# A change to a kernel

A Trainium2 kernel in raw Bass. Each change is traced through the code before it is run; then its result is given, and at the end why.

## The inputs

The reference program's inputs, by name, type and shape:

~~~text
L0_attn_inputs: float32 [32, 256, 128]
L0_attn_Wq: float32 [128, 64]
L0_attn_Wk: float32 [128, 64]
L0_attn_Wg1: float32 [128, 16]
L0_attn_Wg2: float32 [16, 64]
L0_attn_Wv: float32 [128, 128]
L0_attn_Wg: float32 [128, 128]
L0_attn_bg: float32 [128]
L0_attn_Wo: float32 [128, 128]
L0_ffn_router_w: float32 [8, 128]
L0_ffn_w1: float32 [8, 128, 256]
L0_ffn_w2: float32 [8, 256, 128]
~~~

## The kernel

This version passes the check below.

~~~python
from contextlib import ExitStack
import concourse.bass as bass
from concourse import mybir
ALU = mybir.AluOpType
ACT = mybir.ActivationFunctionType
AX_X = mybir.AxisListType.X
F32 = mybir.dt.float32
F16 = mybir.dt.float16
U32 = mybir.dt.uint32
P = 128
TILES = 4
TOK = TILES * P
HEADS, DK, DV = 16, 4, 8
KW = HEADS * DK
SW = HEADS * DK * DV
EXPERTS = 8
FH = 2
GATE_NORM = 16.0
EPS = 1e-5
CQ, CK, CG, CR, CV, CO, CW = 0, 64, 128, 192, 200, 328, 456
def gla_moe_kernel(nc, x, Wq, Wk, Wg1, Wg2, Wv, Wg, bg, Wo, router_w, w1, w2, out):
    blocks = x.shape[0] * x.shape[1] // TOK
    assert blocks % 2 == 0 and blocks >= 8
    xb = x.rearrange("(n s) (c p) d -> n p (s c) d", s=2, p=P)
    ob = out.rearrange("(n s) (c p) d -> n p (s c) d", s=2, p=P)
    with ExitStack() as ctx:
        def sb(name, shape, dt=F32):
            return ctx.enter_context(nc.sbuf_tensor(name, shape, dt))
        def sem(name):
            return ctx.enter_context(nc.semaphore(name))
        def ps(name):
            return ctx.enter_context(nc.psum_tensor(name, [P, 512], F32))
        h_ps = [ps(f"h_ps{i}") for i in range(4)]
        y_ps = [ps(f"y_ps{i}") for i in range(2)]
        state_ps = ps("state_ps")
        misc_ps = ps("misc_ps")
        wall = sb("wall", [P, CW])
        wall_hi, wall_lo = sb("wall_hi", [P, CW], F16), sb("wall_lo", [P, CW], F16)
        w1_raw, w2_raw = sb("w1_raw", [P, EXPERTS, 256]), sb("w2_raw", [P, EXPERTS, FH, P])
        w1_hi, w1_lo = sb("w1_hi", [P, EXPERTS, 256], F16), sb("w1_lo", [P, EXPERTS, 256], F16)
        w2_hi, w2_lo = sb("w2_hi", [P, EXPERTS, FH, P], F16), sb("w2_lo", [P, EXPERTS, FH, P], F16)
        wo = sb("wo", [P, P])
        wg1_in, wg2_in, router_in = sb("wg1_in", [P, 16]), sb("wg2_in", [16, KW]), sb("router_in", [EXPERTS, P])
        wg1_t = sb("wg1_t", [16, P])
        vmean = sb("vmean", [P, HEADS])
        bg_row, ones_row, bias = sb("bg_row", [1, P]), sb("ones_row", [1, P]), sb("bias", [P, P])
        ident, tri, first_half = sb("ident", [P, P]), sb("tri", [P, P]), sb("first_half", [P, P])
        second_half, last_row, decay_sum = sb("second_half", [P, P]), sb("last_row", [P, P]), sb("decay_sum", [P, P])
        expert_no = sb("expert_no", [P, TILES, EXPERTS])
        minus_half = sb("minus_half", [P, TILES * HEADS])
        x_in = [sb(f"x_in{i}", [P, TILES, P]) for i in range(2)]
        x_res = [sb(f"x_res{i}", [P, TILES, P]) for i in range(2)]
        y_out = [sb(f"y_out{i}", [P, TILES, P]) for i in range(2)]
        acc = [sb(f"acc{i}", [P, TILES, P]) for i in range(2)]
        attn = [sb(f"attn{i}", [P, TOK]) for i in range(2)]
        xt_hi = [sb(f"xt_hi{i}", [P, TOK], F16) for i in range(2)]
        xt_lo = [sb(f"xt_lo{i}", [P, TOK], F16) for i in range(2)]
        proj = [sb(f"proj{i}", [P, TILES, CW]) for i in range(2)]
        q_dec, k_dec, carry_dec = sb("q_dec", [P, TILES, KW]), sb("k_dec", [P, TILES, KW]), sb("carry_dec", [P, 2, KW])
        mix = [sb(f"mix{i}", [P, TILES, EXPERTS]) for i in range(2)]
        stats, moments = sb("stats", [P, TILES, 6]), sb("moments", [P, TILES, 2])
        var_eps, rstd = sb("var_eps", [P, TILES]), sb("rstd", [P, TILES])
        xn = sb("xn", [P, TILES, P])
        kg_neg, kg_exp, kg_ln, log_g = (sb(n, [P, TILES, KW]) for n in ("kg_neg", "kg_exp", "kg_ln", "log_g"))
        e_pos, e_neg = sb("e_pos", [P, TILES, KW]), sb("e_neg", [P, TILES, KW])
        top, top_no = sb("top", [P, TILES, 8]), sb("top_no", [P, TILES, 8], U32)
        top_nof, gap, gap_t = sb("top_nof", [P, TILES, 8]), sb("gap", [P, TILES]), sb("gap_t", [P, TILES])
        p1, p2 = sb("p1", [P, TILES]), sb("p2", [P, TILES])
        pick1, pick2 = sb("pick1", [P, TILES, EXPERTS]), sb("pick2", [P, TILES, EXPERTS])
        kv = [sb(f"kv{i}", [P, SW]) for i in range(4)]
        carry = [sb(f"carry{i}", [P, SW]) for i in range(2)]
        qs = [sb(f"qs{i}", [P, SW]) for i in range(2)]
        o, o_sq = sb("o", [P, TILES, P]), sb("o_sq", [P, TILES, P])
        o_var, o_r = sb("o_var", [P, TILES * HEADS]), sb("o_r", [P, TILES * HEADS])
        o_ve, o_ln = sb("o_ve", [P, TILES * HEADS]), sb("o_ln", [P, TILES * HEADS])
        gate_in, gate_t, gate = (sb(n, [P, TILES, P]) for n in ("gate_in", "gate_t", "gate"))
        o_n, go = sb("o_n", [P, TILES, P]), sb("go", [P, TILES, P])
        go_t = sb("go_t", [P, TOK])
        sil_t, fin1, fin2 = (sb(n, [P, TOK]) for n in ("sil_t", "fin1", "fin2"))
        h_act = [[sb(f"h_act{i}{f}", [P, TOK]) for f in range(FH)] for i in range(2)]
        h_hi = [[sb(f"h_hi{i}{f}", [P, TOK], F16) for f in range(FH)] for i in range(4)]
        h_lo = [[sb(f"h_lo{i}{f}", [P, TOK], F16) for f in range(FH)] for i in range(4)]
        w_small, w_moe, consts, ones_made = sem("w_small"), sem("w_moe"), sem("consts"), sem("ones_made")
        wprep, wprep_pe, split_done = sem("wprep"), sem("wprep_pe"), sem("split_done")
        dve_past = sem("dve_past")
        x_loaded = [sem(f"x_loaded{i}") for i in range(2)]
        res_loaded = [sem(f"res_loaded{i}") for i in range(2)]
        stored = [sem(f"stored{i}") for i in range(2)]
        ln_step, rstd_done, xn_done = sem("ln_step"), sem("rstd_done"), sem("xn_done")
        xt_turned, xt_hi_done, xt_lo_done = sem("xt_turned"), sem("xt_hi_done"), sem("xt_lo_done")
        proj_done, proj_copied = sem("proj_done"), sem("proj_copied")
        router_step, gap_done, gap_t_done, mix_done = sem("router_step"), sem("gap_done"), sem("gap_t_done"), sem("mix_done")
        kg_neg_done, kg_exp_done, kg_ln_done, log_g_done = (
            sem("kg_neg_done"), sem("kg_exp_done"), sem("kg_ln_done"), sem("log_g_done"))
        decay_done, e_done, q_done, k_done = sem("decay_done"), sem("e_done"), sem("q_done"), sem("k_done")
        kv_done, state_done, carry_done = sem("kv_done"), sem("state_done"), sem("carry_done")
        qs_done, o_done, o_sq_done, o_var_done, o_ve_done, o_ln_done, o_r_done = (
            sem("qs_done"), sem("o_done"), sem("o_sq_done"), sem("o_var_done"), sem("o_ve_done"), sem("o_ln_done"),
            sem("o_r_done"))
        gate_in_done, gate_t_done, gate_done, o_n_done, go_done = (
            sem("gate_in_done"), sem("gate_t_done"), sem("gate_done"), sem("o_n_done"), sem("go_done"))
        go_turned, go_t_done, wo_done, attn_done = sem("go_turned"), sem("go_t_done"), sem("wo_done"), sem("attn_done")
        up_done, gelu_done = sem("up_done"), sem("gelu_done")
        lo_done = [sem(f"lo_done{f}") for f in range(FH)]
        down_done, added = sem("down_done"), sem("added")
        sil_done, fin1_done, fin2_done, out_done = sem("sil_done"), sem("fin1_done"), sem("fin2_done"), sem("out_done")
        STATE_SLOTS = (0, 2, 4, 5)
        def wait(eng, s, value):
            if not isinstance(value, int) or value > 0:
                eng.wait_ge(s, value)
        def phases(eng, phase):
            def run(pair, k, least, most):
                def at(d):
                    i = k + d
                    return (2 * pair + i, pair + i // 2, i % 2) if least <= d <= most else None
                phase(at)
            run(0, -2, 2, 2)
            run(0, -1, 1, 2)
            run(0, 0, 0, 2)
            run(0, 1, -1, 2)
            run(0, 2, -2, 2)
            with eng.Fori(1, blocks // 2 - 2) as pair:
                run(pair, 1, -2, 2)
                run(pair, 2, -2, 2)
            run(0, blocks - 3, -2, 2)
            run(0, blocks - 2, -2, 1)
            run(0, blocks - 1, -2, 0)
            run(0, blocks, -2, -1)
            run(0, blocks + 1, -2, -2)
        block = ctx.enter_context(nc.Block())
        @block.sync
        def _(sp):
            sp.dma_start(x_in[0][:, :, :], xb[0]).then_inc(x_loaded[0], 16)
            for dst, src in ((wall[:, CQ:CQ + KW], Wq), (wall[:, CK:CK + KW], Wk), (wall[:, CV:CV + P], Wv),
                             (wall[:, CO:CO + P], Wg), (wg1_in[:, :], Wg1), (wg2_in[:, :], Wg2),
                             (router_in[:, :], router_w), (wo[:, :], Wo),
                             (bg_row[:, :], bg.rearrange("(a n) -> a n", a=1))):
                sp.dma_start(dst, src).then_inc(w_small, 16)
            sp.dma_start(w1_raw[:, :, :], w1.rearrange("e d f -> d e f")).then_inc(w_moe, 16)
            sp.dma_start(w2_raw[:, :, :, :], w2.rearrange("e (h p) d -> p e h d", p=P)).then_inc(w_moe, 16)
            def phase(at):
                if at(2) and not (isinstance(at(2)[0], int) and at(2)[0] == 0):
                    n, half, par = at(2)
                    wait(sp, xn_done, n - 1)
                    sp.dma_start(x_in[par][:, :, :], xb[n]).then_inc(x_loaded[par], 16)
                if at(-1):
                    m, mh, mp = at(-1)
                    wait(sp, out_done, m - 1)
                    sp.dma_start(x_res[mp][:, :, :], xb[m]).then_inc(res_loaded[mp], 16)
                if at(-2):
                    b, bh, bp = at(-2)
                    wait(sp, out_done, b + 1)
                    sp.dma_start(ob[b], y_out[bp][:, :, :]).then_inc(stored[bp], 16)
            phases(sp, phase)
            sp.wait_ge(stored[0], 16 * (blocks // 2))
            sp.wait_ge(stored[1], 16 * (blocks // 2))
        @block.gpsimd
        def _(pool):
            pool.memset(ones_row[:, :], 1.0).then_inc(ones_made, 1)
            made = 0
            for m, v in ((ident, 0.0), (tri, 1.0), (first_half, 1.0), (second_half, 1.0), (last_row, 1.0),
                         (carry[0], 0.0), (carry[1], 0.0), (minus_half, -0.5)):
                pool.memset(m[:, :], v).then_inc(consts, 1)
                made += 1
            for e in range(EXPERTS):
                pool.memset(expert_no[:, :, e:e + 1], float(e)).then_inc(consts, 1)
                made += 1
            pool.wait_ge(consts, made)
            for m, op, base, rows, cols, fill in (
                    (ident, ALU.not_equal, 0, 1, -1, 1.0),
                    (tri, ALU.is_ge, 0, -1, 1, 0.0),
                    (first_half, ALU.is_ge, P // 2 - 1, -1, 0, 0.0),
                    (second_half, ALU.is_ge, -(P // 2), 1, 0, 0.0),
                    (last_row, ALU.is_ge, 1 - P, 1, 0, 0.0)):
                pool.affine_select(out=m[:, :], in_=m[:, :], compare_op=op, fill=fill, base=base,
                                   pattern=[[cols, P]], channel_multiplier=rows).then_inc(consts, 1)
            def outer(b, bp, j):
                if j == 0:
                    wait(pool, k_done, b + 1)
                    wait(pool, state_done, 4 * b)
                kk = k_dec[:, j, :].rearrange("p (h k a) -> p h k a", h=HEADS, a=1).broadcast_to([P, HEADS, DK, DV])
                vv = proj[bp][:, j, CV:CV + P].rearrange("p (h a v) -> p h a v", h=HEADS, a=1).broadcast_to([P, HEADS, DK, DV])
                pool.tensor_tensor(kv[j][:, :].rearrange("p (h k v) -> p h k v", h=HEADS, k=DK), kk, vv,
                                   ALU.mult).then_inc(kv_done, 1)
            def low(b, e):
                h = h_act[e % 2][1]
                wait(pool, down_done, 8 * b + e - 3)
                wait(pool, gelu_done, 16 * b + 2 * e + 2)
                pool.tensor_tensor(h_lo[e % 4][1][:, :], h[:, :], h_hi[e % 4][1][:, :],
                                   ALU.subtract).then_inc(lo_done[1], 1)
            def phase(at):
                for e in range(EXPERTS):
                    if at(2) and e == 4:
                        n, half, par = at(2)
                        wait(pool, ln_step, 3 * n + 3)
                        wait(pool, xn_done, n)
                        pool.tensor_tensor(rstd[:, :], var_eps[:, :], minus_half[:, 0:TILES],
                                           ALU.pow).then_inc(rstd_done, 1)
                    if at(0):
                        low(at(0)[0], e)
                    if at(-1) and e < 2:
                        m, mh, mp = at(-1)
                        outer(m, mp, 2 + e)
                    if at(-2) and e == 2:
                        m2, _, bp = at(-2)
                        wait(pool, attn_done, m2 + 1)
                        wait(pool, added, 8 * m2 + 8)
                        wait(pool, fin2_done, m2)
                        pool.tensor_tensor(fin1[:, :], acc[bp][:, :, :].rearrange("p t d -> p (t d)"), attn[bp][:, :],
                                           ALU.mult).then_inc(fin1_done, 1)
                    if at(0) and e == 4:
                        b, bh, bp = at(0)
                        wait(pool, gate_done, b)
                        pool.tensor_tensor(gate_in[:, :, :], proj[bp][:, :, CO:CO + P],
                                           bias[:, :].rearrange("p (a n) -> p a n", a=1).broadcast_to([P, TILES, P]),
                                           ALU.add).then_inc(gate_in_done, 1)
                    if at(0) and e == 6:
                        b, bh, bp = at(0)
                        wait(pool, e_done, 3 * b + 3)
                        wait(pool, qs_done, 4 * b)
                        pool.tensor_tensor(k_dec[:, :, :], proj[bp][:, :, CK:CK + KW], e_neg[:, :, :],
                                           ALU.mult).then_inc(k_done, 1)
                        outer(b, bp, 0)
                        pool.tensor_tensor(q_dec[:, :, :], proj[bp][:, :, CQ:CQ + KW], e_pos[:, :, :],
                                           ALU.mult).then_inc(q_done, 1)
                    if at(0) and e == 7:
                        outer(b, bp, 1)
            phases(pool, phase)
        @block.scalar
        def _(act):
            def gelu(b, e):
                for f in range(FH):
                    wait(act, up_done, 16 * b + 2 * e + f + 1)
                    wait(act, down_done, 8 * b + e - 3)
                    wait(act, lo_done[f], 8 * b + e - 1)
                    act.activation(h_hi[e % 4][f][:, :], h_ps[e % 2 * 2 + f][:, :], ACT.Gelu)
                    act.activation(h_act[e % 2][f][:, :], h_ps[e % 2 * 2 + f][:, :], ACT.Gelu).then_inc(gelu_done, 1)
            def exponentials(m, b, n):
                act.preload_act_table_set("natural_log_exp_and_others")
                if m is not None:
                    wait(act, o_ve_done, m + 1)
                    wait(act, o_r_done, m)
                    act.activation(o_ln[:, :], o_ve[:, :], ACT.Ln).then_inc(o_ln_done, 1)
                if n is not None:
                    wait(act, kg_neg_done, n + 1)
                    wait(act, kg_ln_done, n)
                    act.activation(kg_exp[:, :, :], kg_neg[:, :, :], ACT.Exp).then_inc(kg_exp_done, 1)
                if b is not None:
                    wait(act, decay_done, b + 1)
                    wait(act, q_done, b)
                    wait(act, carry_done, 2 * b)
                    dec = misc_ps[:, 0:TILES * KW].rearrange("p (t k) -> p t k", t=TILES)
                    act.activation(e_neg[:, :, :], dec, ACT.Exp, scale=-1.0 / GATE_NORM).then_inc(e_done, 1)
                    act.activation(e_pos[:, :, :], dec, ACT.Exp, scale=1.0 / GATE_NORM).then_inc(e_done, 1)
                    act.activation(carry_dec[:, :, :],
                                   misc_ps[:, TILES * KW:(TILES + 2) * KW].rearrange("p (s k) -> p s k", s=2),
                                   ACT.Exp, scale=1.0 / GATE_NORM).then_inc(e_done, 1)
                if m is not None:
                    wait(act, o_ln_done, m + 1)
                    wait(act, o_n_done, m)
                    act.activation(o_r[:, :], o_ln[:, :], ACT.Exp, scale=-0.5).then_inc(o_r_done, 1)
                if n is not None:
                    wait(act, kg_exp_done, n + 1)
                    wait(act, log_g_done, n)
                    act.activation(kg_ln[:, :, :], kg_exp[:, :, :], ACT.Ln, bias=1.0).then_inc(kg_ln_done, 1)
            def phase(at):
                for e in range(EXPERTS):
                    if at(0):
                        b = at(0)[0]
                        gelu(b, e)
                        if e == 5:
                            wait(act, gate_in_done, b + 1)
                            wait(act, gate_done, b)
                            act.activation(gate_t[:, :, :], gate_in[:, :, :], ACT.Tanh, scale=0.5).then_inc(gate_t_done, 1)
                    if at(-2):
                        m2, _, bp = at(-2)
                        if e == 0:
                            wait(act, go_turned, m2 + 1)
                            wait(act, wo_done, m2)
                            act.activation(go_t[:, :], misc_ps[:, :], ACT.Copy).then_inc(go_t_done, 1)
                        if e == 1:
                            wait(act, wo_done, m2 + 1)
                            wait(act, fin1_done, m2 - 1)
                            act.activation(attn[bp][:, :], misc_ps[:, :], ACT.Copy).then_inc(attn_done, 1)
                    if at(-1):
                        m, _, mp = at(-1)
                        if e == 3:
                            wait(act, added, 8 * m + 8)
                            wait(act, fin2_done, m)
                            act.activation(sil_t[:, :], acc[mp][:, :, :].rearrange("p t d -> p (t d)"), ACT.Tanh,
                                           scale=0.5).then_inc(sil_done, 1)
                        if e == 5:
                            wait(act, o_done, 4 * m + 4)
                            wait(act, o_var_done, m)
                            act.activation(o_sq[:, :, :], o[:, :, :], ACT.Square).then_inc(o_sq_done, 1)
                    if at(2):
                        n, half, par = at(2)
                        if e == 7:
                            wait(act, xt_turned, n + 1)
                            wait(act, up_done, 16 * (n - 1))
                            wait(act, proj_done, 4 * (n - 1))
                            act.activation(xt_hi[par][:, :], misc_ps[:, :], ACT.Copy).then_inc(xt_hi_done, 1)
                    if at(1):
                        n, half, par = at(1)
                        if e in (2, 3, 4, 5):
                            for j in (e - 2,):
                                wait(act, proj_done, 4 * n + j + 1)
                                if j == 0:
                                    wait(act, gate_in_done, n - 1)
                                    wait(act, kv_done, 4 * (n - 1))
                                    wait(act, mix_done, n - 1)
                                    wait(act, q_done, n - 1)
                                    wait(act, log_g_done, n - 1)
                                act.activation(proj[par][:, j, :], misc_ps[:, 0:CW], ACT.Copy).then_inc(proj_copied, 1)
                        if e == 7:
                            wait(act, gap_done, n + 1)
                            wait(act, router_step, 5 * n - 1)
                            act.activation(gap_t[:, :], gap[:, :], ACT.Tanh, scale=0.5).then_inc(gap_t_done, 1)
                    if e == 6:
                        exponentials(*(at(d)[0] if at(d) else None for d in (-1, 0, 1)))
            phases(act, phase)
        @block.vector
        def _(dve):
            dve.wait_ge(w_small, 16 * 9)
            dve.tensor_reduce(vmean[:, :], wall[:, CV:CV + P].rearrange("p (h v) -> p h v", v=DV), AX_X,
                              ALU.add).then_inc(wprep, 1)
            dve.tensor_scalar(wall[:, CK:CK + KW], wall[:, CK:CK + KW], DK ** -0.5, None, ALU.mult).then_inc(wprep, 1)
            dve.wait_ge(wprep_pe, 1)
            dve.tensor_copy(wg1_t[:, :], misc_ps[0:16, 0:P]).then_inc(wprep, 1)
            dve.tensor_copy(wall[:, CR:CR + EXPERTS], misc_ps[:, P:P + EXPERTS]).then_inc(wprep, 1)
            dve.tensor_copy(bias[:, :], misc_ps[:, 2 * P:3 * P]).then_inc(wprep, 1)
            dve.wait_ge(wprep, 5)
            vv = wall[:, CV:CV + P].rearrange("p (h v) -> p h v", v=DV)
            dve.scalar_tensor_tensor(out=vv, in0=vmean[:, :].rearrange("p (h a) -> p h a", a=1).broadcast_to([P, HEADS, DV]),
                                     scalar=-1.0 / DV, in1=vv, op0=ALU.mult, op1=ALU.add).then_inc(wprep, 1)
            dve.wait_ge(wprep_pe, 2)
            dve.tensor_copy(wall[:, CG:CG + KW], misc_ps[:, 3 * P:3 * P + KW]).then_inc(wprep, 1)
            dve.wait_ge(consts, 16 + 5)
            dve.tensor_tensor(decay_sum[:, :], tri[:, :], first_half[:, :], ALU.subtract).then_inc(wprep, 1)
            dve.wait_ge(wprep, 8)
            dve.tensor_copy(wall_hi[:, :], wall[:, :]).then_inc(wprep, 1)
            dve.wait_ge(wprep, 9)
            dve.tensor_tensor(wall_lo[:, :], wall[:, :], wall_hi[:, :], ALU.subtract).then_inc(split_done, 1)
            def split_moe():
                dve.wait_ge(w_moe, 32)
                dve.tensor_copy(w1_hi[:, :, :], w1_raw[:, :, :]).then_inc(wprep, 1)
                dve.tensor_copy(w2_hi[:, :, :, :], w2_raw[:, :, :, :]).then_inc(wprep, 1)
                dve.wait_ge(wprep, 11)
                dve.tensor_tensor(w1_lo[:, :, :], w1_raw[:, :, :], w1_hi[:, :, :], ALU.subtract).then_inc(split_done, 1)
                dve.tensor_tensor(w2_lo[:, :, :, :], w2_raw[:, :, :, :], w2_hi[:, :, :, :],
                                  ALU.subtract).then_inc(split_done, 1)
            def layer_norm(n, half, par):
                wait(dve, x_loaded[par], 16 * (half + 1))
                wait(dve, ln_step, 3 * n - 1)
                wait(dve, xn_done, n)
                wait(dve, rstd_done, n)
                for j in range(TILES):
                    i = dve.bn_stats(stats[:, j, :], x_in[par][:, j, :])
                i.then_inc(ln_step, 1)
                wait(dve, ln_step, 3 * n + 1)
                dve.sem_inc(dve_past, 1)
                for j in range(TILES):
                    i = dve.bn_aggr(moments[:, j, :], stats[:, j, :])
                i.then_inc(ln_step, 1)
                wait(dve, ln_step, 3 * n + 2)
                dve.tensor_scalar(var_eps[:, :], moments[:, :, 1], EPS, None, ALU.add).then_inc(ln_step, 1)
            def normalise(n, half, par):
                wait(dve, rstd_done, n + 1)
                wait(dve, xt_turned, n)
                for j in range(TILES):
                    i = dve.tensor_scalar(xn[:, j, :], x_in[par][:, j, :], moments[:, j, 0:1], rstd[:, j:j + 1],
                                          ALU.subtract, ALU.mult)
                i.then_inc(xn_done, 1)
            def x_low(n, par):
                wait(dve, xt_hi_done, n + 1)
                dve.tensor_tensor(xt_lo[par][:, :], misc_ps[:, :], xt_hi[par][:, :], ALU.subtract).then_inc(xt_lo_done, 1)
            def negative_abs(n, par):
                wait(dve, proj_copied, 4 * n + 4)
                wait(dve, kg_exp_done, n)
                kg = proj[par][:, :, CG:CG + KW]
                dve.scalar_tensor_tensor(out=kg_neg[:, :, :], in0=kg, scalar=-1.0, in1=kg, op0=ALU.mult,
                                         op1=ALU.min).then_inc(kg_neg_done, 1)
            def router(n, par):
                wait(dve, mix_done, n)
                wait(dve, gap_t_done, n)
                dve.sem_inc(dve_past, 1)
                for j in range(TILES):
                    i = dve.max(top[:, j, :], proj[par][:, j, CR:CR + EXPERTS])
                i.then_inc(router_step, 1)
                wait(dve, router_step, 5 * n + 1)
                dve.tensor_tensor(gap[:, :], top[:, :, 1], top[:, :, 0], ALU.subtract).then_inc(gap_done, 1)
                for j in range(TILES):
                    i = dve.max_index(top_no[:, j, :], top[:, j, :], proj[par][:, j, CR:CR + EXPERTS])
                i.then_inc(router_step, 1)
                wait(dve, router_step, 5 * n + 2)
                dve.tensor_copy(top_nof[:, :, :], top_no[:, :, :]).then_inc(router_step, 1)
                wait(dve, router_step, 5 * n + 3)
                for k, pick in enumerate((pick1, pick2)):
                    i = dve.tensor_tensor(pick[:, :, :], expert_no[:, :, :],
                                          top_nof[:, :, k:k + 1].broadcast_to([P, TILES, EXPERTS]), ALU.is_equal)
            def mix_weights(n, par):
                wait(dve, gap_t_done, n + 1)
                dve.tensor_scalar(p1[:, :], gap_t[:, :], -0.5, 0.5, ALU.mult, ALU.add)
                dve.tensor_scalar(p2[:, :], gap_t[:, :], 0.5, 0.5, ALU.mult, ALU.add).then_inc(router_step, 1)
                wait(dve, router_step, 5 * n + 4)
                for pick, pk in ((pick1, p1), (pick2, p2)):
                    i = dve.tensor_tensor(pick[:, :, :], pick[:, :, :],
                                          pk[:, :].rearrange("p (t a) -> p t a", a=1).broadcast_to([P, TILES, EXPERTS]), ALU.mult)
                i.then_inc(router_step, 1)
                wait(dve, router_step, 5 * n + 5)
                wait(dve, added, 8 * (n - 1))
                dve.tensor_tensor(mix[par][:, :, :], pick1[:, :, :], pick2[:, :, :], ALU.add).then_inc(mix_done, 1)
            def log_gate(n, par):
                wait(dve, kg_ln_done, n + 1)
                wait(dve, decay_done, n)
                dve.scalar_tensor_tensor(out=log_g[:, :, :], in0=proj[par][:, :, CG:CG + KW], scalar=0.0,
                                         in1=kg_ln[:, :, :], op0=ALU.min, op1=ALU.subtract).then_inc(log_g_done, 1)
            def carry_on(b, bp, s):
                wait(dve, state_done, 4 * b + 2 * s + 1)
                wait(dve, state_done, 4 * (b - 1) + 2 * s + 2)
                dd = carry_dec[96:P, s, :].rearrange("p (h k a) -> p h k a", h=HEADS, a=1).broadcast_to([P - 96, HEADS, DK, DV])
                dve.tensor_tensor(carry[s][96:P, :].rearrange("p (h k v) -> p h k v", h=HEADS, k=DK),
                                  state_ps[96:P, :].rearrange("p (h k v) -> p h k v", h=HEADS, k=DK), dd,
                                  ALU.mult).then_inc(carry_done, 1)
            def read_state(b, bp, j):
                wait(dve, o_done, 4 * b + j - 1)
                wait(dve, state_done, 4 * b + j + 1)
                wait(dve, q_done, b + 1)
                qq = q_dec[:, j, :].rearrange("p (h k a) -> p h k a", h=HEADS, a=1).broadcast_to([P, HEADS, DK, DV])
                dve.tensor_tensor(qs[j % 2][:, :].rearrange("p (h k v) -> p h k v", h=HEADS, k=DK),
                                  state_ps[:, :].rearrange("p (h k v) -> p h k v", h=HEADS, k=DK), qq,
                                  ALU.mult).then_inc(qs_done, 1)
            def sum_keys(b, bp, j):
                wait(dve, qs_done, 4 * b + j + 1)
                if j == 0:
                    wait(dve, o_n_done, b)
                dve.tensor_reduce(o[:, j, :].rearrange("p (h v) -> p h v", h=HEADS),
                                  qs[j % 2][:, :].rearrange("p (h k v) -> p h v k", h=HEADS, k=DK), AX_X,
                                  ALU.add).then_inc(o_done, 1)
            def head_var(b):
                wait(dve, o_sq_done, b + 1)
                wait(dve, o_ln_done, b)
                dve.tensor_reduce(o_var[:, :], o_sq[:, :, :].rearrange("p t (h v) -> p (t h) v", v=DV), AX_X,
                                  ALU.add).then_inc(o_var_done, 1)
                wait(dve, o_var_done, b + 1)
                dve.tensor_scalar(o_ve[:, :], o_var[:, :], 4.0 / DV, 4.0 * EPS, ALU.mult,
                                  ALU.add).then_inc(o_ve_done, 1)
            def gate_silu(b):
                wait(dve, gate_t_done, b + 1)
                wait(dve, go_done, b)
                dve.scalar_tensor_tensor(out=gate[:, :, :], in0=gate_t[:, :, :], scalar=1.0, in1=gate_in[:, :, :],
                                         op0=ALU.add, op1=ALU.mult).then_inc(gate_done, 1)
            def gated(b):
                wait(dve, o_r_done, b + 1)
                wait(dve, go_done, b)
                dve.tensor_tensor(o_n[:, :, :].rearrange("p t (h v) -> p (t h) v", v=DV),
                                  o[:, :, :].rearrange("p t (h v) -> p (t h) v", v=DV),
                                  o_r[:, :].rearrange("p (h a) -> p h a", a=1).broadcast_to([P, TILES * HEADS, DV]),
                                  ALU.mult).then_inc(o_n_done, 1)
                wait(dve, o_n_done, b + 1)
                wait(dve, gate_done, b + 1)
                wait(dve, go_turned, b)
                dve.tensor_tensor(go[:, :, :], o_n[:, :, :], gate[:, :, :], ALU.mult).then_inc(go_done, 1)
            def low(b, e):
                wait(dve, down_done, 8 * b + e - 3)
                wait(dve, gelu_done, 16 * b + 2 * e + 1)
                dve.tensor_tensor(h_lo[e % 4][0][:, :], h_act[e % 2][0][:, :], h_hi[e % 4][0][:, :],
                                  ALU.subtract).then_inc(lo_done[0], 1)
            def add_expert(b, bp, e):
                wait(dve, down_done, 8 * b + e + 1)
                if e == 0:
                    wait(dve, mix_done, b + 1)
                    wait(dve, fin1_done, b - 1)
                else:
                    wait(dve, added, 8 * b + e)
                for j in range(TILES):
                    y, w = y_ps[e % 2][:, j * P:(j + 1) * P], mix[bp][:, j, e:e + 1]
                    if e == 0:
                        i = dve.tensor_scalar(acc[bp][:, j, :], y, w, None, ALU.mult)
                    else:
                        i = dve.scalar_tensor_tensor(out=acc[bp][:, j, :], in0=y, scalar=w, in1=acc[bp][:, j, :],
                                                     op0=ALU.mult, op1=ALU.add)
                i.then_inc(added, 1)
            def finish(b, bh, bp):
                wait(dve, fin1_done, b + 1)
                wait(dve, sil_done, b + 1)
                wait(dve, out_done, b)
                dve.scalar_tensor_tensor(out=fin2[:, :], in0=sil_t[:, :], scalar=1.0, in1=fin1[:, :], op0=ALU.add,
                                         op1=ALU.mult).then_inc(fin2_done, 1)
                wait(dve, fin2_done, b + 1)
                wait(dve, res_loaded[bp], 16 * (bh + 1))
                wait(dve, stored[bp], 16 * bh)
                dve.scalar_tensor_tensor(out=y_out[bp][:, :, :].rearrange("p t d -> p (t d)"), in0=fin2[:, :],
                                         scalar=0.5, in1=x_res[bp][:, :, :].rearrange("p t d -> p (t d)"),
                                         op0=ALU.mult, op1=ALU.add).then_inc(out_done, 1)
            def phase(at):
                for e in range(EXPERTS):
                    if at(1) and e == 6:
                        negative_abs(at(1)[0], at(1)[2])
                    if at(0):
                        low(at(0)[0], e)
                    if at(0) and e >= 4:
                        add_expert(at(0)[0], at(0)[2], e - 4)
                    if at(-1) and e < 4:
                        add_expert(at(-1)[0], at(-1)[2], EXPERTS - 4 + e)
                    if at(2) and e == 3:
                        layer_norm(*at(2))
                    if at(2) and e == 6:
                        normalise(*at(2))
                    if at(-2) and e == 2:
                        finish(*at(-2))
                    if at(1):
                        n, half, par = at(1)
                        if e == 0:
                            x_low(n, par)
                        if e == 6:
                            router(n, par)
                        if e == 7:
                            log_gate(n, par)
                            mix_weights(n, par)
                        if e == 4 and not at(0):
                            split_moe()
                    if at(-1):
                        m, mh, mp = at(-1)
                        for j, slot in enumerate(STATE_SLOTS):
                            if e == slot:
                                if j % 2 == 0:
                                    carry_on(m, mp, j // 2)
                                read_state(m, mp, j)
                                sum_keys(m, mp, j)
                        if e == 1:
                            gate_silu(m)
                        if e == 6:
                            head_var(m)
                        if e == 7:
                            gated(m)
            phases(dve, phase)
        @block.tensor
        def _(pe):
            pe.wait_ge(consts, 16 + 5)
            pe.wait_ge(ones_made, 1)
            pe.wait_ge(w_small, 16 * 9)
            pe.transpose(misc_ps[0:16, 0:P], wg1_in[:, :], ident[:, :])
            pe.transpose(misc_ps[:, P:P + EXPERTS], router_in[:, :], ident[0:EXPERTS, 0:EXPERTS])
            pe.matmul(misc_ps[:, 2 * P:3 * P], ones_row[:, :], bg_row[:, :], start=True, stop=True).then_inc(wprep_pe, 1)
            pe.wait_ge(wprep, 5)
            pe.matmul(misc_ps[:, 3 * P:3 * P + KW], wg1_t[:, :], wg2_in[:, :], start=True, stop=True).then_inc(wprep_pe, 1)
            pe.wait_ge(split_done, 1)
            def three(dst, a_hi, a_lo, b_hi, b_lo, start=True, stop=True):
                pe.matmul(dst, a_hi, b_hi, start=start, stop=False)
                pe.matmul(dst, a_hi, b_lo, start=False, stop=False)
                return pe.matmul(dst, a_lo, b_hi, start=False, stop=stop)
            def up(b, bp, e):
                if e == 0:
                    wait(pe, xt_lo_done, b + 1)
                    if isinstance(b, int) and b == 0:
                        pe.wait_ge(split_done, 3)
                for f in range(FH):
                    wait(pe, gelu_done, 16 * b + 2 * e + f - 3)
                    c = slice(f * P, (f + 1) * P)
                    three(h_ps[e % 2 * 2 + f][:, :], w1_hi[:, e, c], w1_lo[:, e, c], xt_hi[bp][:, :],
                          xt_lo[bp][:, :]).then_inc(up_done, 1)
            def down(b, e):
                wait(pe, lo_done[0], 8 * b + e + 1)
                wait(pe, lo_done[1], 8 * b + e + 1)
                wait(pe, added, 8 * b + e - 1)
                for j in range(TILES):
                    c = slice(j * P, (j + 1) * P)
                    for f in range(FH):
                        i = three(y_ps[e % 2][:, c], h_hi[e % 4][f][:, c], h_lo[e % 4][f][:, c], w2_hi[:, e, f, :],
                                  w2_lo[:, e, f, :], start=(f == 0), stop=(f == FH - 1))
                i.then_inc(down_done, 1)
            def project(n, par, j):
                if j == 0:
                    wait(pe, xt_lo_done, n + 1)
                    wait(pe, attn_done, n - 2)
                else:
                    wait(pe, proj_copied, 4 * n + j)
                c = slice(j * P, (j + 1) * P)
                three(misc_ps[:, 0:CW], xt_hi[par][:, c], xt_lo[par][:, c], wall_hi[:, :],
                      wall_lo[:, :]).then_inc(proj_done, 1)
            def states(b, j):
                wait(pe, kv_done, 4 * b + j + 1)
                wait(pe, qs_done, 4 * b + j)
                if j % 2 == 0:
                    pe.matmul(state_ps[:, :], tri[:, :], kv[j][:, :], start=True, stop=True).then_inc(state_done, 1)
                else:
                    wait(pe, carry_done, 2 * b + j // 2 + 1)
                    pe.matmul(state_ps[:, :], tri[:, :], kv[j][:, :], start=True, stop=False)
                    pe.matmul(state_ps[:, :], last_row[:, :], carry[j // 2][:, :], start=False,
                              stop=True).then_inc(state_done, 1)
            def decay(b, last):
                wait(pe, log_g_done, b + 1)
                if last:
                    wait(pe, attn_done, b - 1)
                else:
                    wait(pe, proj_copied, 4 * b + 8)
                pe.matmul(misc_ps[:, 0:TILES * KW], decay_sum[:, :],
                          log_g[:, :, :].rearrange("p t k -> p (t k)"), start=True, stop=True)
                dst = misc_ps[:, TILES * KW:(TILES + 2) * KW].rearrange("p (s k) -> p s k", s=2)
                pe.matmul(dst, second_half[:, :], log_g[:, 0:TILES:2, :], start=True, stop=False)
                pe.matmul(dst, first_half[:, :], log_g[:, 1:TILES:2, :], start=False,
                          stop=True).then_inc(decay_done, 1)
            def phase(at):
                for e in range(EXPERTS):
                    if at(0):
                        b = at(0)[0]
                        up(b, at(0)[2], e)
                        if e == 6:
                            decay(b, not at(1))
                    if at(2) and e == 7:
                        n, half, par = at(2)
                        wait(pe, xn_done, n + 1)
                        wait(pe, e_done, 3 * (n - 1))
                        if isinstance(n, int) and n == 1:
                            wait(pe, proj_copied, 4)
                        for j in range(TILES):
                            i = pe.transpose(misc_ps[:, j * P:(j + 1) * P], xn[:, j, :], ident[:, :])
                        i.then_inc(xt_turned, 1)
                    if at(-2):
                        m2 = at(-2)[0]
                        if e == 0:
                            wait(pe, go_done, m2 + 1)
                            if at(1):
                                wait(pe, xt_lo_done, m2 + 4)
                            elif at(-1):
                                wait(pe, e_done, 3 * (m2 + 2))
                            else:
                                wait(pe, attn_done, m2)
                            for j in range(TILES):
                                i = pe.transpose(misc_ps[:, j * P:(j + 1) * P], go[:, j, :], ident[:, :])
                            i.then_inc(go_turned, 1)
                        if e == 1:
                            wait(pe, go_t_done, m2 + 1)
                            for j in range(TILES):
                                c = slice(j * P, (j + 1) * P)
                                i = pe.matmul(misc_ps[:, c], go_t[:, c], wo[:, :], start=True, stop=True)
                            i.then_inc(wo_done, 1)
                    if at(1) and e in (2, 3, 4, 5):
                        project(at(1)[0], at(1)[2], e - 2)
                    if at(0) and e >= 3:
                        down(b, e - 3)
                    if at(-1) and e < 3:
                        down(at(-1)[0], EXPERTS - 3 + e)
                    if at(-1) and e in STATE_SLOTS:
                        states(at(-1)[0], STATE_SLOTS.index(e))
            phases(pe, phase)
_INS = ['L0_attn_inputs', 'L0_attn_Wq', 'L0_attn_Wk', 'L0_attn_Wg1', 'L0_attn_Wg2', 'L0_attn_Wv', 'L0_attn_Wg',
        'L0_attn_bg', 'L0_attn_Wo', 'L0_ffn_router_w', 'L0_ffn_w1', 'L0_ffn_w2']
_OUTS = [((32, 256, 128), 'float32')]
def kernel(**inputs):
    import numpy as _np
    import concourse.bacc as _bacc
    from concourse import mybir as _mybir
    from concourse.bass_utils import run_bass_kernel_spmd as _run
    nc = _bacc.Bacc("TRN2", target_bir_lowering=False, num_devices=1)
    arrays, args = {}, []
    for name in _INS:
        a = _np.ascontiguousarray(inputs[name])
        arrays[f"in_{name}_dram"] = a
        args.append(nc.dram_tensor(f"in_{name}_dram", a.shape, _mybir.dt.from_np(a.dtype), kind="ExternalInput").ap())
    for i, (shape, dtype) in enumerate(_OUTS):
        dt = _mybir.dt.from_np(_np.dtype(dtype))
        args.append(nc.dram_tensor(f"out_{i}_dram", shape, dt, kind="ExternalOutput").ap())
    gla_moe_kernel(nc, *args)
    r = _run(nc, [arrays], core_ids=[0])
    got = tuple(r.results[0][f"out_{i}_dram"] for i in range(len(_OUTS)))
    return got[0]
~~~

## The check

Each version is built for the chip and then run in the instruction-level simulator with its race detector on. The run must end, and the outputs must be finite and agree with the reference within bounds. A version can fail by a data race, a semaphore race, a deadlock, NaN or inf, wrong values, a read of memory that it has not written, or a refusal by the build. The simulator fills memory that was never written with NaN and refuses most reads of bytes that still belong to an earlier tile. The race detector takes semaphore waits and drains, with what follows from them, as order. Queue order serves between TensorE's matmuls and transposes, except in the row-tile case below; on another engine it does not order a compute instruction's write after an earlier compute instruction's read, whatever the distance. It also counts as data races, when nothing orders them, two engines on one PSUM bank and 32-partition quadrant, reads included; two matmuls from different row tiles of one tiling mode into one bank and quadrant; and two Pool instructions in which different Q7 cores both read or both write the same 16 partitions, the cores being counted from each operand's start partition. A wait on an engine's compute instruction covers its earlier compute instructions. Most reads of SBUF or PSUM bytes last written under another tensor's name are refused, padding included.

## Change 1, to the kernel above

~~~diff
--- before.py
+++ after.py
@@ -265,6 +265,11 @@
                     act.activation(kg_ln[:, :, :], kg_exp[:, :, :], ACT.Ln, bias=1.0).then_inc(kg_ln_done, 1)
             def phase(at):
                 for e in range(EXPERTS):
+                    if at(-1) and e == 6:
+                        m = at(-1)[0]
+                        wait(act, o_done, 4 * m + 4)
+                        wait(act, o_var_done, m)
+                        act.activation(o_sq[:, :, :], o[:, :, :], ACT.Square).then_inc(o_sq_done, 1)
                     if at(0):
                         b = at(0)[0]
                         gelu(b, e)
@@ -289,10 +294,6 @@
                             wait(act, fin2_done, m)
                             act.activation(sil_t[:, :], acc[mp][:, :, :].rearrange("p t d -> p (t d)"), ACT.Tanh,
                                            scale=0.5).then_inc(sil_done, 1)
-                        if e == 5:
-                            wait(act, o_done, 4 * m + 4)
-                            wait(act, o_var_done, m)
-                            act.activation(o_sq[:, :, :], o[:, :, :], ACT.Square).then_inc(o_sq_done, 1)
                     if at(2):
                         n, half, par = at(2)
                         if e == 7:
@@ -497,6 +498,8 @@
                 for e in range(EXPERTS):
                     if at(1) and e == 6:
                         negative_abs(at(1)[0], at(1)[2])
+                    if at(-1) and e == 6:
+                        head_var(at(-1)[0])
                     if at(0):
                         low(at(0)[0], e)
                     if at(0) and e >= 4:
@@ -505,10 +508,22 @@
                         add_expert(at(-1)[0], at(-1)[2], EXPERTS - 4 + e)
                     if at(2) and e == 3:
                         layer_norm(*at(2))
-                    if at(2) and e == 6:
+                    if at(2) and e == 5:
                         normalise(*at(2))
                     if at(-2) and e == 2:
                         finish(*at(-2))
+                    if at(-1):
+                        m, mh, mp = at(-1)
+                        for j, slot in enumerate(STATE_SLOTS):
+                            if e == slot:
+                                if j % 2 == 0:
+                                    carry_on(m, mp, j // 2)
+                                read_state(m, mp, j)
+                                sum_keys(m, mp, j)
+                        if e == 1:
+                            gate_silu(m)
+                        if e == 7:
+                            gated(m)
                     if at(1):
                         n, half, par = at(1)
                         if e == 0:
@@ -520,20 +535,6 @@
                             mix_weights(n, par)
                         if e == 4 and not at(0):
                             split_moe()
-                    if at(-1):
-                        m, mh, mp = at(-1)
-                        for j, slot in enumerate(STATE_SLOTS):
-                            if e == slot:
-                                if j % 2 == 0:
-                                    carry_on(m, mp, j // 2)
-                                read_state(m, mp, j)
-                                sum_keys(m, mp, j)
-                        if e == 1:
-                            gate_silu(m)
-                        if e == 6:
-                            head_var(m)
-                        if e == 7:
-                            gated(m)
             phases(dve, phase)
         @block.tensor
         def _(pe):
@@ -606,8 +607,12 @@
                     if at(0):
                         b = at(0)[0]
                         up(b, at(0)[2], e)
-                        if e == 6:
-                            decay(b, not at(1))
+                    if at(0) and e >= 3:
+                        down(b, e - 3)
+                    if at(-1) and e < 3:
+                        down(at(-1)[0], EXPERTS - 3 + e)
+                    if at(0) and e == 6:
+                        decay(b, not at(1))
                     if at(2) and e == 7:
                         n, half, par = at(2)
                         wait(pe, xn_done, n + 1)
@@ -638,10 +643,6 @@
                             i.then_inc(wo_done, 1)
                     if at(1) and e in (2, 3, 4, 5):
                         project(at(1)[0], at(1)[2], e - 2)
-                    if at(0) and e >= 3:
-                        down(b, e - 3)
-                    if at(-1) and e < 3:
-                        down(at(-1)[0], EXPERTS - 3 + e)
                     if at(-1) and e in STATE_SLOTS:
                         states(at(-1)[0], STATE_SLOTS.index(e))
             phases(pe, phase)
~~~

### Trace

1. The hunks, in order.
 - ACT: the Square that writes `o_sq` moves from `e == 5` to the head of `e == 6`, before `gelu(b, 6)`. It touches `o`, `o_sq`, `o_done`, `o_var_done`, `o_sq_done`.
 - ACT: the old Square lines at `e == 5` go, with both of their waits.
 - DVE: `head_var` goes to the head of `e == 6`, after `negative_abs` and before `low`. It touches `o_var`, `o_ve`.
 - DVE: `normalise` moves from `e == 6` to `e == 5`. It touches `xn`, `rstd_done`, `xt_turned`, `xn_done`.
 - DVE: the `at(-1)` block (`carry_on`, `read_state`, `sum_keys`, `gate_silu`, `gated`) moves ahead of the `at(1)` block (`x_low`, `router`, `log_gate`, `mix_weights`, `split_moe`). It touches `state_ps`, `carry`, `qs`, `o`, and the timing of `xt_lo`.
 - PE: `down` moves to directly after `up`, ahead of `decay`, the transposes and `project`. It touches `y_ps`, `lo_done`, `added`, `down_done`.
 - No buffer, bank, shape or semaphore is added.

2. ACT Square. Does the later place starve anything? Its waits travel with it: `wait(act, o_done, 4 * m + 4)` and `wait(act, o_var_done, m)`. For m=0 it needs `o_done` 4, the fourth `sum_keys`, which DVE issues at e=5 (slot 5 of `STATE_SLOTS`). `head_var` waits for `o_sq_done` m+1 at the DVE head of e=6. ACT reaches the Square after its own e=5, which needs `up_done` for expert 5, `gate_in_done`, and `proj_done` 4n+4 from PE at e=5. None of these needs DVE e=6. The `o_ve_done` wait in `exponentials` comes later in ACT e=6, after the Square. This hunk closes.

3. `head_var` memory. Is `o_var` rewritten while the earlier `tensor_scalar` still reads it? `wait(dve, o_ln_done, b)` covers that: Ln of block b-1 waited for `o_ve_done` b, which that `tensor_scalar` raises. The `o_sq` read is ordered by `o_sq_done`, and the next Square waits for `o_var_done`. The move keeps all of these.

4. `normalise` at e=5. `wait(dve, rstd_done, n + 1)` is met by Pool at e=4, which waits for `ln_step` 3n+3 from `layer_norm` at DVE e=3. The write of `xn` after the previous PE reads is covered by `wait(dve, xt_turned, n)`, raised at PE e=7 of the phase before. The reload of `x_in` still waits for `xn_done`. No cycle and no lost wait.

5. PE `down`. Does placing it earlier block PE on something that PE issues later? At iteration e it handles expert k=e-3. It needs `lo_done` 8b+k+1 (DVE and Pool iteration e-3) and `added` 8b+k-1, that is, expert k-2, added by DVE at iteration e-1. For e=6: k=3, `added` 8b+2, DVE e=5; nothing there waits for `decay` of PE e=6. For e=7: k=4, `added` 8b+3, DVE e=6, behind `negative_abs` (`proj_copied`, PE e=5) and `head_var` (step 2). For at(-1) and e=0: k=5 of m needs `lo_done` from the previous phase and `added` 8m+4, expert 3 at DVE e=7 of the previous phase. No cycle arises from `down` itself.

6. `down` and PSUM. Each `y_ps` bank is rewritten only after `added` 8b+k-1, which is completion of the DVE reads two experts back, so the bank pair stays ordered. `decay` still waits for `log_g_done` and `proj_copied` 4b+8 before it writes `misc_ps`. These close.

7. DVE block swap, e=0. The new order at e=0 is `low(b,0)`, `add_expert(m,4)`, then `carry_on(m, mp, 0)`, `read_state`, `sum_keys`, and only then `x_low(n, par)`. Does PE need `x_low` before it gives the state? PE at e=0 runs `up(b,0)`, `down(m,5)`, then the `at(-2)` part, and last `states(m,0)`. The `at(-2)` part says: `if at(1): wait(pe, xt_lo_done, m2 + 4)`.

8. First trips with numbers.
 - Phase 0 (b=0): there is no `at(-1)`; `x_low(1)` at e=0 brings `xt_lo_done` to 2 (`x_low(0)` came in the phase before).
 - Phase 1 (b=1, m=0, n=2): there is no `at(-2)`, since `run(0, 1, -1, 2)` has least -1. PE `up(1,0)` needs `xt_lo_done` 2, already there. `states(0,0)` waits for `kv_done` 1 from Pool, so `state_done` becomes 1, `carry_on` passes, and then `x_low(2)` brings `xt_lo_done` to 3. `state_done` ends the phase at 4. The new order does no harm here.
 - Phase 2 (b=2, m=1, m2=0, n=3): `run(0, 2, -2, 2)` has all five offsets. PE passes `up(2,0)` (`xt_lo_done` 3) and `down(1,5)`, waits for `go_done` 1 (met by `gated(0)` of phase 1), then waits for `xt_lo_done` 4.
 - The only instruction that raises it to 4 is `x_low(3)` on DVE in this same e=0.
 - DVE first meets `carry_on(1, 1, 0)`: `wait(dve, state_done, 4 * b + 2 * s + 1)` = 5. Only `states(1,0)` raises it to 5, and it lies after the blocked wait in PE's stream.

9. Can another path release either side? `xt_lo_done` is incremented only in `x_low`, on DVE. `state_done` is incremented only in `states`, on PE. Both streams stop at a wait in program order, so neither can pass. PE holds at `xt_lo_done` 4 with value 3; DVE holds at `state_done` 5 with value 4. ACT then stops on `go_turned` 1 at e=0, and the rest follow. In the kernel before the change `x_low` preceded `carry_on`, which broke this circle.

10. Remaining places of the swap. At e=7 `gated(m)` now precedes `log_gate` and `mix_weights`. It waits for `o_r_done`, which ACT raises at e=6 from `o_ln`, ahead of its wait for `log_g_done` n. That wait is for the previous block, so no second circle is seen. At e=2, 4 and 5 the `at(1)` block on DVE has only `split_moe`, in a phase without `at(0)`, so the order there is immaterial. Own waits order the memory in the moved calls: `qs` by `o_done`, `carry` by `state_done`, `xt_lo` by `xt_hi_done`.

11. Weighing. Steps 2 to 6 leave no race, and phases 0 and 1 run through. The circle in step 8 does not depend on timing: it holds on every schedule at e=0 of the third block's phase, before anything is stored from that phase. The forecast is a hang between PE's `xt_lo_done` wait and DVE's `state_done` wait.

Verdict before the run: it deadlocks (chance of passing: 2 in 100).

### Result

The version deadlocked.

~~~text
DeadlockException: Deadlock detected!
simulate(): machine quiescent with 16 timeline(s) still parked — deadlock:
  Core 0: DVE waits for PE, PE waits for DVE.
  The program has branches, so an instruction said to be still to come may never run.
  Core 0: DVE is stuck at I-2215 (EventSemaphore, just before kernel.py:423): state_done (Sem135) is 4 and must be >= 5. PE I-4146 (Matmult, kernel.py:587) would add 1, but comes 5 instructions after I-4140, where PE is stuck; 27 more instructions would add to it.
  Core 0: PE is stuck at I-4140 (Matmult, kernel.py:636): xt_lo_done (Sem119) is 3 and must be >= 4. DVE I-2225 (TensorTensor, kernel.py:377) would add 1, but comes 6 instructions after I-2215, where DVE is stuck; 4 more instru
~~~

## Trying a fix

Step 8 already found this circle: DVE sits before `carry_on` with `state_done` at 4, needing 5, and PE sits before the `go` transposes with `xt_lo_done` at 3, needing 4. The repair lets `x_low` precede `carry_on` at `e == 0`. The message is cut.

~~~diff
--- before.py
+++ after.py
@@ -513,4 +513,6 @@
                     if at(-2) and e == 2:
                         finish(*at(-2))
+                    if at(1) and e == 0:
+                        x_low(at(1)[0], at(1)[2])
                     if at(-1):
                         m, mh, mp = at(-1)
@@ -527,6 +529,4 @@
                     if at(1):
                         n, half, par = at(1)
-                        if e == 0:
-                            x_low(n, par)
                         if e == 6:
                             router(n, par)
~~~

`x_low` waits only for `xt_hi_done`, which ACT raises at `e == 7` of the previous phase, so PE passes its wait and reaches `states`. No count changes, and each `x_low` still runs once. The remaining risk lies in the moved `down`, `head_var` and `normalise`, hidden behind the hang. Their waits lead to earlier slots, or to the Square at the head of ACT's `e == 6`, so a second circle looks improbable. Chance of passing: 93 in 100.

The patched version passed the check.

The run confirms that PE and DVE no longer block each other and that the moved calls pass together; no run tested one of those moves alone, and the patched version was not run on a chip. The patch cures the fault. It gives up only the part of the swap at `e == 0`, where `x_low` again comes ahead of `carry_on`; at `e == 7` `gated` still precedes `log_gate`. The code shows no other place to mend.

## Why change 1 failed

The deciding rule is in the code: each stream waits in program order, and each of the two increments has one source, so the two waits may not both stand ahead of the increment that the other stream needs. One may: in the patched version PE still waits for `xt_lo_done` ahead of `states`, because DVE issues `x_low` ahead of its own wait for `state_done`. Before the change, the place of `x_low` ahead of `carry_on` protected these lines. A chip would hang too (not run): the Trainium skill's page on debugging hangs lists an unsatisfiable set of semaphore waits as a cause.

The trace in hindsight. The forecast was right. Step 8 decided it, and step 9's claim of sole sources agrees with the code.

Step 6 is false in one phrase: "`decay` still waits for `log_g_done` and `proj_copied` 4b+8". For the last block `decay(b, not at(1))` takes `last` as true and waits for `attn_done` b-1 instead. The hang comes before that phase.

The pass of the patched version settles, for the simulator, step 10's doubt about `gated` ahead of `log_gate`, and the moves of the Square, `head_var`, `normalise` and `down` as a whole, which the repair leaves in place.

To carry over. When blocks of one engine's stream are reordered, list for each wait moved earlier the instruction that meets it on the other engine, and check whether that engine first waits for something now issued later here; test each kind of phase, including the first in which all pipeline offsets are present and the last ones, where some waits take another branch.
